# A change to a kernel

A Trainium2 kernel in raw Bass. Each change is traced through the code before it is run; then its result is given, and at the end why.

## The inputs

From the reference program:

~~~python
kernel_name = 'mk_macaron_d1_jaxref_r4_a49bb4'
_drawn_inputs = setup_inputs
def setup_inputs(seed: int=0):
    np.random.seed(seed)
    _w = jnp.asarray
    def _L0_attn_setup():
        import jax, jax.numpy as jnp
        import numpy as np
        B, T, D, H = (4, 512, 256, 16)
        HD = D // H
        EPS = 1e-05
        NEG = 10000000000.0
        key = jax.random.key(seed)
        k1, k2, k3 = jax.random.split(key, 3)
        return {'target': jax.random.normal(k1, (B, T, D), dtype=jnp.float32), 'w_qkv': jax.random.normal(k2, (D, 3 * D), dtype=jnp.float32) * 0.02, 'w_proj': jax.random.normal(k3, (D, D), dtype=jnp.float32) * (0.02 / np.sqrt(24.0)), 'b_proj': jnp.zeros((D,), dtype=jnp.float32), 'ln_gamma': jnp.ones((D,), dtype=jnp.float32), 'ln_beta': jnp.zeros((D,), dtype=jnp.float32)}
    _L0_attn_in = _L0_attn_setup()
    def _L0_ffn_setup():
        import jax, jax.numpy as jnp
        import numpy as np
        B, T, D_IN, D_OUT = (4, 512, 256, 256)
        N_EXPERTS, N_ACTIVE = (8, 2)
        key = jax.random.key(seed)
        k1, k2, k3, k4, k5 = jax.random.split(key, 5)
        s_in = 1.0 / np.sqrt(D_IN)
        x = jax.random.normal(k1, (B, T, D_IN), dtype=jnp.float32)
        w_router = jax.random.uniform(k2, (N_EXPERTS, D_IN), jnp.float32, -s_in, s_in)
        b_router = jax.random.uniform(k3, (N_EXPERTS,), jnp.float32, -s_in, s_in)
        w_experts = jax.random.uniform(k4, (N_EXPERTS, D_OUT, D_IN), jnp.float32, -s_in, s_in)
        b_experts = jax.random.uniform(k5, (N_EXPERTS, D_OUT), jnp.float32, -s_in, s_in)
        return {'x': x, 'w_router': w_router, 'b_router': b_router, 'w_experts': w_experts, 'b_experts': b_experts}
    _L0_ffn_in = _L0_ffn_setup()
    _d = {'L0_attn_target': _L0_attn_in['target'], 'L0_attn_w_qkv': _L0_attn_in['w_qkv'], 'L0_attn_w_proj': _L0_attn_in['w_proj'], 'L0_attn_b_proj': _L0_attn_in['b_proj'], 'L0_attn_ln_gamma': _L0_attn_in['ln_gamma'], 'L0_attn_ln_beta': _L0_attn_in['ln_beta'], 'L0_ffn_w_router': _L0_ffn_in['w_router'], 'L0_ffn_b_router': _L0_ffn_in['b_router'], 'L0_ffn_w_experts': _L0_ffn_in['w_experts'], 'L0_ffn_b_experts': _L0_ffn_in['b_experts']}
    _x0 = _d['L0_attn_target']
    _d['L0_attn_target'] = jax.random.normal(jax.random.fold_in(jax.random.key(seed), 1), (4, 1024, 256), dtype=_x0.dtype)
    del _x0
    return _d
def setup_inputs(seed=0):
    import zlib
    import numpy as np
    out = dict(_drawn_inputs(seed))
    spreads = {'L0_attn_b_proj': (0.0, 0.1),
     'L0_attn_ln_gamma': (1.0, 0.2),
     'L0_attn_ln_beta': (0.0, 0.1)}
    factors = {'L0_attn_w_qkv': 8.0, 'L0_attn_w_proj': 8.0}
    for name, (base, spread) in spreads.items():
        noise = np.random.default_rng([zlib.crc32(name.encode()), seed]).standard_normal(out[name].shape)
        drawn = base * np.exp(spread * noise) if base else spread * noise
        out[name] = jnp.asarray(drawn.astype(out[name].dtype))
    for name, factor in factors.items():
        out[name] = (out[name] * factor).astype(out[name].dtype)
    return out
~~~

## The kernel

This version passes the check below. Parts that the changes do not touch are left out, as marked.

~~~python
from contextlib import ExitStack
import concourse.bass as bass
import numpy as np
from concourse import mybir
F32 = mybir.dt.float32
F32R = mybir.dt.float32r
BF16 = mybir.dt.bfloat16
ALU = mybir.AluOpType
ACT = mybir.ActivationFunctionType
AX = mybir.AxisListType
ds = bass.ds
P = 128
BATCH, SEQ, D = 4, 1024, 256
TOK = BATCH * SEQ
NT = TOK // P
DK = D // P
NE = 8
HEADS, HD = 16, 16
CH = 512
TPC = CH // P
NCH = TOK // CH
EPS = 1e-5
GH = 4
HGS = HEADS // GH
NG = BATCH * HGS
KT = SEQ // P
# ... lines 27 to 35 left out
def at(events):
    return max(events, 0) + CREDIT if isinstance(events, int) else events + CREDIT
# ... lines 38 to 47 left out
def build(nc, x, w_qkv, w_proj, b_proj, ln_gamma, ln_beta, w_router, b_router, w_experts, b_experts, out):
# ... lines 49 to 60 left out
    s.b_proj, s.ln_gamma, s.ln_beta = (row.rearrange("(a d) -> a d", a=1).broadcast_to([P, D])
                                       for row in (b_proj, ln_gamma, ln_beta))
    with ExitStack() as ctx:
        def sb(name, shape, dt=F32, scope=ctx):
            return scope.enter_context(nc.sbuf_tensor(name, shape, dt))
        s.xs = sb("xs", [P, NT, D])
        s.ln2 = sb("ln2", [P, NT, 2])
# ... lines 68 to 71 left out
        s.gamma = sb("gamma", [P, D])
# ... lines 73 to 75 left out
        s.before = sb("before", [P, TPC * NE, NE])
# ... lines 77 to 81 left out
        with ExitStack() as early:
            s.wqk = [sb(f"wqk{n}", [P, DK, 2 * D], F32R, early) for n in range(2)]
            s.wv = sb("wv", [P, DK, D], F32, early)
            ffn_phase(nc, s, True)
        ffn_phase(nc, s, False)
def ffn_phase(nc, s, first):
    with ExitStack() as ctx:
# ... lines 89 to 112 left out
        q.normed_stats, q.normed_aggr, q.std_done = sem("normed_stats"), sem("normed_aggr"), sem("std_done")
        q.rstd_done, q.norm_ready, q.xh_ready = sem("rstd_done"), sem("norm_ready"), sem("xh_ready")
# ... lines 115 to 120 left out
        q.apart = sem("apart")
        if first:
            q.st2, q.aggr2, q.std2, q.rstd2, q.norm2 = sem("st2"), sem("aggr2"), sem("std2"), sem("rstd2"), sem("norm2")
# ... lines 124 to 127 left out
        else:
            q.num_loaded0, q.num_loaded1, q.att_ready = sem("num_loaded0"), sem("num_loaded1"), sem("att_ready")
            q.proj_bank, q.resid_ready, q.resid_bias, q.xa_ready = sem("proj_bank"), sem("resid_ready"), sem("resid_bias"), sem("xa_ready")
            q.st3, q.aggr3, q.std3, q.rstd3, q.norm3 = sem("st3"), sem("aggr3"), sem("std3"), sem("rstd3"), sem("norm3")
            q.y_ready, q.scaled, q.x_shifted, q.x2_ready = sem("y_ready"), sem("scaled"), sem("x_shifted"), sem("x2_ready")
            q.written = sem("written")
        if not first:
# ... lines 135 to 139 left out
            xb = sb("xb", [P, TPC, D])
            xa = sb("xa", [P, TPC, D])
            yn = sb("yn", [P, TPC, D])
            yg = sb("yg", [P, TPC, D])
            st3, mv3, std3, ln3 = sb("st3", [P, TPC, 6]), sb("mv3", [P, TPC, 2]), sb("std3", [P, TPC, 1]), sb("ln3", [P, TPC, 2])
        st = sb("st", [P, TPC, 6])
        mv = sb("mv", [P, TPC, 2])
        std = sb("std", [P, TPC, 1])
        ln = sb("ln", [P, TPC, 2])
# ... lines 149 to 159 left out
        ybias = [sb(f"ybias{pair}", [P, 2, D]) for pair in range(2)]
# ... lines 161 to 167 left out
        if first:
# ... lines 169 to 172 left out
            st2, mv2, std2 = sb("st2", [P, TPC, 6]), sb("mv2", [P, TPC, 2]), sb("std2", [P, TPC, 1])
            xh2 = sb("xh2", [P, TPC, D])
            xt2 = sb("xt2", [P, DK, CH])
            xt2r = [sb(f"xt2r{n}", [P, DK, CH], F32R) for n in range(2)]
            part = [sb(f"part{n}", [P, 3, CH], BF16) for n in range(4)]
            rest = [sb(f"rest{n}", [P, CH]) for n in range(2)]
        pairs = 2
        last_slot = NCH if first else NCH - 1
        def slots(engine, slot):
            slot(0, 0, 0)
            with engine.Fori(0, pairs) as i:
                for u in range(1, 3):
                    slot(2 * i + u, u % 2, i + u // 2)
            for c in range(1 + 2 * pairs, last_slot + 1):
                slot(c, c % 2, c // 2)
        def exists(c):
# ... lines 189 to 195 stand in the diff
            dve.wait_ge(n_st, at(m + 1))
            dve.sem_inc(q.apart, 1)
# ... lines 198 to 203 stand in the diff
            dve.scalar_tensor_tensor(out=out_ln[:, :, 1:2], in0=mv_[:, :, 0:1], scalar=-1.0, in1=out_ln[:, :, 0:1],
                                     op0=ALU.mult, op1=ALU.mult).then_inc(n_rd, 1)
        def std_of(act, m, mv_, std_, n_ag, n_sd):
            act.wait_ge(n_ag, at(m + 1))
            act.activation(std_[:], mv_[:, :, 1:2], ACT.Sqrt, bias=s.eps[:, 0:1]).then_inc(n_sd, 1)
        def normalize(act, dst, src, ln_, done):
            for t in range(TPC):
                last = act.activation(dst[:, t, :], src(t), ACT.Identity, scale=ln_(t, 0), bias=ln_(t, 1))
            last.then_inc(done, 1)
        def row(c, t):
            return ds(TPC * c + t, 1)
        def xs_tile(m):
            return lambda t: s.xs[:, row(m, t), :].rearrange("p a d -> p (a d)")
        def ln2_of(m):
            return lambda t, n: s.ln2[:, row(m, t), n:n + 1].rearrange("p a b -> p (a b)")
        def transpose_chunk(dst, src):
            for h in range(DK):
                for t in range(TPC):
                    last = nc.tensor.transpose(dst[h][:, t * P:(t + 1) * P], src[:, t, h * P:(h + 1) * P], s.ident[:])
# ... lines 223 to 239 left out
        with nc.Block() as block:
            @block.sync
            def _(sp):
                if first:
                    def load_x(n, lo, hi):
                        sp.dma_start(s.xs[:, lo * TPC:hi * TPC, :], s.x_in[:, lo * TPC:hi * TPC, :]).then_inc(q.x_in[n], 16)
# ... lines 246 to 251 left out
                for one in every if first else every + a.every:
                    sp.sem_inc(one, CREDIT)
                if first:
# ... lines 255 to 263 left out
                    sp.dma_start(s.gamma[:], s.ln_gamma).then_inc(q.later_in, 16)
                    sp.dma_start(s.beta[:], s.ln_beta).then_inc(q.later_in, 16)
                def load_attention(m, par):
# ... lines 267 to 270 left out
                    for h in range(DK):
                        rows = s.att_rec[h * KT:(h + 1) * KT, cols].unsqueeze(1).broadcast_to([KT, HD, CH])
                        sp.dma_start(rec[par][:, h, :], rows).then_inc(loaded, 16)
                def store_parts(m):
                    for j in range(4):
                        dst = (s.q_parts, s.k_parts)[j // 2]
                        sp.wait_ge(q.qk_lo, at(4 * m + j + 1))
                        sp.dma_start(dst[:, (j % 2) * P:(j % 2 + 1) * P, ds(CH * m, CH)].rearrange("a p n -> p a n"),
                                     part[j][:]).then_inc(q.stored[j], 16)
                def slot(c, par, nth):
                    if first:
                        if exists(c - 1):
                            store_parts(c - 1)
                    else:
                        if exists(c + 3):
                            load_attention(c + 3, 1 - par)
                        sp.wait_ge(q.x_ready, at(TPC * c + TPC))
# ... lines 288 to 301 stand in the diff
                if first:
                    sp.wait_ge(q.later_in, 16 * 4)
                    for j in range(4):
                        sp.wait_ge(q.stored[j], at(16 * NCH))
                else:
                    sp.wait_ge(q.written, at(16 * NCH))
            @block.gpsimd
            def _(pool):
                if first:
                    pool.memset(s.ident[:], 0.0).then_inc(q.consts, 1)
                    pool.memset(s.before[:], 1.0).then_inc(q.consts, 1)
                    pool.memset(s.eps[:], EPS).then_inc(q.consts, 1)
                    pool.wait_ge(q.consts, 3)
# ... lines 315 to 323 left out
                def add_tiles(c, which):
                    for t in which:
                        pool.wait_ge(q.combined, at(8 * (TPC * c + t) + 8))
                        pool.sem_inc(q.apart, 1)
                        pool.tensor_tensor(s.xs[:, row(c, t), :].rearrange("p a d -> p (a d)"), acc[t % 2][0][:],
                                           acc[t % 2][1][:], ALU.add).then_inc(q.x_ready, 1)
# ... lines 330 to 334 left out
                def add_bias(m):
                    pool.wait_ge(q.resid_ready, at(m + 1))
                    pool.wait_ge(q.xa_ready, at(2 * m))
                    wide = s.bproj[:].unsqueeze(1).broadcast_to([P, TPC, D])
                    pool.tensor_tensor(residb[:], resid[:], wide, ALU.add).then_inc(q.resid_bias, 1)
                def shift_x(m):
                    pool.wait_ge(q.x2_ready, at(m))
                    pool.sem_inc(q.apart, 1)
                    pool.tensor_tensor(xb[:], s.xs[:, tiles(m), :], s.beta[:].unsqueeze(1).broadcast_to([P, TPC, D]),
                                       ALU.add).then_inc(q.x_shifted, 1)
                def affine_add(m):
                    pool.wait_ge(q.y_ready, at(m + 1))
                    pool.tensor_tensor(yg[:], yn[:], s.gamma[:].unsqueeze(1).broadcast_to([P, TPC, D]),
                                       ALU.mult).then_inc(q.scaled, 1)
                    pool.wait_ge(q.scaled, at(m + 1))
                    pool.wait_ge(q.x_shifted, at(m + 1))
                    pool.sem_inc(q.apart, 1)
                    pool.tensor_tensor(s.xs[:, tiles(m), :], yg[:], xb[:], ALU.add).then_inc(q.x2_ready, 1)
                def slot(c, par, nth):
                    if first:
                        if exists(c):
                            add_tiles(c, range(TPC))
                        if exists(c - 1):
                            low_parts(c - 1)
                    else:
                        if exists(c + 2):
                            affine_add(c + 2)
                        add_tiles(c, (0, 1))
                        if exists(c + 3):
                            add_bias(c + 3)
                            shift_x(c + 3)
                        add_tiles(c, (2, 3))
                if first:
                    clear_masks()
                else:
# ... lines 370 to 385 stand in the diff
            @block.scalar
            def _(act):
                def weights_hi(banks):
                    for k in banks:
                        act.wait_ge(q.w_turned, k + 1)
                        if k == 0:
                            src, dst = ring[0][:, 0:DK * NE], s.wr[0][:].rearrange("p k e -> p (k e)")
                        else:
                            n, half = divmod(k - 1, DK)
                            src, dst = ring[k % 4][:], s.we[0][:, half, n * CH:(n + 1) * CH]
                        act.activation(dst, src, ACT.Copy).then_inc(q.w_hi, 1)
                def split_hi(m, par):
                    act.wait_ge(q.turned, at(m + 1))
                    act.wait_ge(q.ffn_bank, at(16 * (m - 1)))
# ... lines 400 to 409 left out
                def bias_out(c, pair):
                    act.wait_ge(q.bias_done, at(2 * c + pair + 1))
                    act.wait_ge(q.combined, at(8 * (TPC * (c - 1) + 2 * pair + 2)))
                    act.activation(ybias[pair][:].rearrange("p t d -> p (t d)"), pb[:], ACT.Copy).then_inc(q.bias_ready, 1)
                def norm(m):
                    std_of(act, m, mv, std, q.normed_aggr, q.std_done)
                    act.wait_ge(q.norm_ready, at(m + 1))
                    act.wait_ge(q.turned, at(m))
                    act.sem_inc(q.apart, 1)
                    normalize(act, xh, xs_tile(m), lambda t, n: ln[:, t, n:n + 1], q.xh_ready)
                def norm2(m):
                    std_of(act, m, mv2, std2, q.aggr2, q.std2)
                    act.wait_ge(q.norm2, at(m + 1))
                    act.wait_ge(q.turned2, at(m))
                    act.sem_inc(q.apart, 1)
                    normalize(act, xh2, xs_tile(m), ln2_of(m), q.xh2_ready)
# ... lines 426 to 434 left out
                def v_out(m):
                    for pair in range(2):
                        act.wait_ge(q.v_bank, at(2 * m + pair + 1))
                        act.sem_inc(q.apart, 1)
                        act.activation(s.v_all[:, ds(TPC * m + 2 * pair, 2), :], pt[pair][:].rearrange("p (t d) -> p t d", d=D),
# ... lines 440 to 447 left out
                def residual(m):
                    act.wait_ge(q.resid_bias, at(m))
                    act.sem_inc(q.apart, 1)
                    normalize(act, resid, xs_tile(m), ln2_of(m), q.resid_ready)
                def norm3(m):
                    std_of(act, m, mv3, std3, q.aggr3, q.std3)
                    act.wait_ge(q.norm3, at(m + 1))
                    act.wait_ge(q.scaled, at(m))
                    normalize(act, yn, lambda t: xa[:, t, :], lambda t, n: ln3[:, t, n:n + 1], q.y_ready)
                def slot(c, par, nth):
                    if exists(c):
                        bias_out(c, 0)
                    if first and exists(c - 1):
                        norm2(c - 1)
                    if not first and exists(c + 2):
                        norm3(c + 2)
# ... lines 464 to 483 left out
                if first:
# ... lines 485 to 488 left out
                    act.dma_start(s.wv[:], s.w_v).then_inc(q.v_in, 16)
                    act.wait_ge(q.consts, 3)
                    weights_hi((0,))
                    norm(0)
                    weights_hi(range(1, 5))
                    split_hi(0, 0)
                    weights_hi(range(5, WBANKS))
                    act.wait_ge(q.router_in, 2 * 16)
                    act.sem_inc(q.apart, 1)
                    logits_out(0)
                    act.wait_ge(q.qk_in, 16)
                    act.activation(s.wqk[0][:], wqk_in, ACT.Copy).then_inc(q.wqk_hi, 1)
                    norm(1)
# ... lines 502 to 515 stand in the diff
                            split_hi(0, 0)
                        if (early, block) == (0, 11):
                            logits_out(0)
                    a.scalar(act, lead)
                    norm(1)
                    mask_out(0, 0)
                    residual(2)
                slots(act, slot)
            @block.tensor
            def _(pe):
                def turn(m):
                    pe.wait_ge(q.xh_ready, at(m + 1))
                    if first:
                        pe.wait_ge(q.v_ready, at(2 * (m - 2)))
# ... lines 530 to 539 left out
                def turn_logits(m):
                    pe.wait_ge(q.logits_ready, at(m + 1))
                    pe.sem_inc(q.apart, 1)
# ... lines 543 to 550 left out
                def bias(c, par, pair):
                    pe.wait_ge(q.maskt_ready, at(c + 1))
                    pe.wait_ge(q.bias_ready, at(2 * c + pair))
                    for i in range(2):
                        last = nc.tensor.matmul(pb[:, i * D:(i + 1) * D], mask_t[par][:], s.bias_rows[:, 2 * pair + i, :],
# ... lines 556 to 565 left out
                    pe.wait_ge(q.v_ready, at(2 * m))
                    transpose_chunk(pt, xh2).then_inc(q.turned2, 1)
                def values(m):
                    pe.wait_ge(q.hi2_ready, at(m + 1))
                    for pair in range(2):
                        for i in range(2):
                            for h in range(DK):
                                t = 2 * pair + i
                                last = nc.tensor.matmul(pt[pair][:, i * D:(i + 1) * D], xt2[:, h, t * P:(t + 1) * P],
                                                        s.wv[:, h, :], start=(h == 0), stop=(h == DK - 1))
                        last.then_inc(q.v_bank, 1)
                def queries_keys(m, c):
                    pe.wait_ge(q.lo2_ready, at(m + 1))
                    for j in range(4):
# ... lines 580 to 590 stand in the diff
                                last = nc.tensor.matmul(pt[pair][:, i * D:(i + 1) * D], att[par][:, h, t * P:(t + 1) * P],
                                                        s.wp[:, h, :], start=(h == 0), stop=(h == DK - 1))
                        last.then_inc(q.proj_bank, 1)
                def slot(c, par, nth):
                    if not first and exists(c + 2):
                        project(c + 2, par)
                    if exists(c):
                        bias(c, par, 0)
                        experts(c, par, 0)
                    if exists(c + 1):
                        turn(c + 1)
                    if exists(c):
                        experts(c, par, 1)
                    if exists(c + 1):
# ... lines 605 to 636 left out
                if first:
                    pe.wait_ge(q.consts, 4)
                    turn_weights(range(5))
                    turn(0)
                    turn_weights(range(5, WBANKS))
                    pe.wait_ge(q.w_lo, 1)
                    router(0, 0)
                    turn_logits(0)
                    turn_mask(0, 0)
                    pe.wait_ge(q.bias_placed, 16 * 3 * TPC)
                    pe.wait_ge(q.w_lo, WBANKS)
                    pe.wait_ge(q.v_in, 16)
                    pe.wait_ge(q.wqk_lo, 1)
                else:
# ... lines 651 to 659 stand in the diff
                            router(0, 0)
                        if (early, block) == (0, 11):
                            turn_logits(0)
                    a.tensor(pe, lead)
                    turn_mask(0, 0)
                    pe.wait_ge(a.expd, at(a.nexp * NG))
                    pe.wait_ge(a.o_copied, at(2 * NG))
                slots(pe, slot)
            @block.vector
            def _(dve):
                def weights_lo(banks):
                    for k in banks:
                        dve.wait_ge(q.w_hi, k + 1)
                        if k == 0:
                            src = ring[0][:, 0:DK * NE]
                            hi, lo = (w[:].rearrange("p k e -> p (k e)") for w in s.wr)
                        else:
                            n, half = divmod(k - 1, DK)
                            src = ring[k % 4][:]
                            hi, lo = (w[:, half, n * CH:(n + 1) * CH] for w in s.we)
                        dve.tensor_tensor(lo, src, hi.bitcast(F32), ALU.subtract).then_inc(q.w_lo, 1)
                def bias_parts():
                    dve.wait_ge(q.bias_in, 16)
                    dve.tensor_copy(be_part[:, 0, :], be_in[:]).then_inc(q.bias_step, 1)
                    dve.wait_ge(q.bias_step, 1)
                    dve.tensor_tensor(be_rest[:], be_in[:], be_part[:, 0, :], ALU.subtract).then_inc(q.bias_step, 1)
                    dve.wait_ge(q.bias_step, 2)
                    dve.tensor_copy(be_part[:, 1, :], be_rest[:]).then_inc(q.bias_step, 1)
                    dve.wait_ge(q.bias_step, 3)
                    dve.tensor_tensor(be_part[:, 2, :], be_rest[:], be_part[:, 1, :], ALU.subtract).then_inc(q.bias_step, 1)
                def norm(m):
                    if first and isinstance(m, int) and m <= 2:
                        dve.wait_ge(q.x_in[m], 16)
                        dve.sem_inc(q.apart, 1)
# ... lines 694 to 706 stand in the diff
                        dve.tensor_tensor(xt[par][1][:, h, :], pt[h][:], xt[par][0][:, h, :].bitcast(F32),
                                          ALU.subtract).then_inc(q.lo_ready, 1)
                def split2(m):
                    dve.wait_ge(q.hi2_ready, at(m + 1))
                    dve.wait_ge(q.qk_bank, at(4 * m))
                    dve.tensor_tensor(xt2r[1][:], xt2[:], xt2r[0][:].bitcast(F32), ALU.subtract).then_inc(q.lo2_ready, 1)
                def ranks(m, par):
                    dve.wait_ge(q.logits_turned, at(m + 1))
                    dve.tensor_copy(logits[:], pr[:, 0:TPC * NE]).then_inc(q.logits_copied, 1)
                    dve.wait_ge(q.logits_copied, at(m + 1))
                    other = logits[:].rearrange("p (t e) -> p t e", e=NE).unsqueeze(2).broadcast_to([P, TPC, NE, NE])
                    own = logits[:].unsqueeze(2).broadcast_to([P, TPC * NE, NE])
                    wide = lambda a: a[:].rearrange("p (t e) f -> p t e f", e=NE)
                    own4 = own.rearrange("p (t e) f -> p t e f", e=NE)
# ... lines 721 to 723 left out
                    dve.tensor_tensor(wins[:], eq[:], s.before[:], ALU.mult).then_inc(q.rank_step, 1)
                    dve.wait_ge(q.rank_step, at(5 * m + 3))
                    dve.tensor_tensor(eq[:], wins[:], gt[:], ALU.add).then_inc(q.rank_step, 1)
                    dve.wait_ge(q.rank_step, at(5 * m + 4))
                    dve.tensor_reduce(rank[:], eq[:], AX.X, ALU.add).then_inc(q.rank_step, 1)
# ... lines 729 to 731 left out
                    copies = rank[:].rearrange("p (t e) -> p t e", e=NE).unsqueeze(2).broadcast_to([P, TPC, 3, NE])
                    dve.tensor_scalar(mask[par][:, :, 0:3 * NE].rearrange("p t (a e) -> p t a e", e=NE), copies,
                                      2.0, 0.5, ALU.is_lt, ALU.mult).then_inc(q.mask_ready, 1)
                def combine(c, par, t):
                    done = 8 * (TPC * c + t)
                    for n in range(4):
# ... lines 738 to 742 left out
                        for i in range(2):
# ... lines 744 to 747 left out
                            else:
                                base = (ybias[t // 2][:, t % 2, :], xs_tile(c)(t))[i]
                            dve.scalar_tensor_tensor(out=a[:], in0=ring[n][:, i * D:(i + 1) * D],
                                                     scalar=mask[par][:, t, 2 * n + i:2 * n + i + 1], in1=base,
                                                     op0=ALU.mult, op1=ALU.add).then_inc(q.combined, 1)
                def qk_rests(m):
                    for j in range(4):
                        dve.wait_ge(q.qk_hi, at(4 * m + j + 1))
                        dve.wait_ge(q.qk_lo, at(4 * m + j - 1))
                        dve.tensor_tensor(rest[j % 2][:], ring[j][:], part[j][:, 0, :], ALU.subtract).then_inc(q.qk_rest, 1)
                def attended(m, par, nth):
                    dve.wait_ge((q.num_loaded0, q.num_loaded1)[par], at(16 * 3 * (nth + 1)))
                    dve.wait_ge(q.proj_bank, at(2 * (m - 1)))
                    dve.tensor_tensor(att[par][:], num[par][:], rec[par][:], ALU.mult).then_inc(q.att_ready, 1)
                def add_residual(m):
                    dve.wait_ge(q.resid_bias, at(m + 1))
                    dve.wait_ge(q.y_ready, at(m))
                    for pair in range(2):
                        dve.wait_ge(q.proj_bank, at(2 * m + pair + 1))
# ... lines 767 to 778 stand in the diff
                        split_lo(c + 1, 1 - par)
                    if exists(c):
                        combine(c, par, 1)
                    if not first and exists(c + 3):
                        attended(c + 3, 1 - par, nth + 1 + par)
                    if exists(c):
                        combine(c, par, 2)
                    if exists(c + 1):
                        ranks(c + 1, 1 - par)
                    if first and exists(c - 1):
# ... lines 789 to 794 stand in the diff
                        qk_rests(c - 1)
# ... lines 796 to 801 stand in the diff
                    weights_lo(range(5))
                    split_lo(0, 0)
                    weights_lo(range(5, WBANKS))
                    ranks(0, 0)
# ... lines 806 to 811 stand in the diff
                            last = dve.tensor_scalar(dst[:, t, :], src(t), ln_[:, t, 0:1], ln_[:, t, 1:2], ALU.mult, ALU.add)
# ... lines 813 to 845 stand in the diff
        for lo in range(0, (i + 1) * P, CH):
            width = min(CH, (i + 1) * P - lo)
            yield i, lo, width, CH // width, lo + width == (i + 1) * P
def key_blocks():
    for half in range(SEQ // CH):
        for j in range((half + 1) * CH // P):
            start = max(0, j * P - half * CH)
            yield j, half, start, CH - start
def max_units():
    return [(i, lo, width, range(c, c + hp), diagonal) for i, lo, width, hp, diagonal in query_blocks()
            for c in range(0, GH, hp)]
def exp_units():
    return [[range(c, c + CH // width) for c in range(0, GH, CH // width)] for _, _, _, width in key_blocks()]
def attention(nc, s, ctx):
# ... lines 860 to 864 left out
    early = 9
# ... lines 866 to 902 left out
    apart = sem("apart")
# ... lines 904 to 914 left out
    def lead_step(lead, g, block):
        if isinstance(g.n, int) and g.n >= NG - 2:
            lead(NG - 1 - g.n, block)
    def stream(g):
        rest = [(g + 1, n) for n in range(early, len(munits))] if exists(g + 1) else []
        new = [(g + 2, n) for n in range(early)] if exists(g + 2) else []
        turn = [(g + 1, None)] if exists(g + 1) else []
        return rest + new[:3] + turn + new[3:]
    first_stream = ([(Group(0, 0), n) for n in range(len(munits))] + [(Group(0, 1), n) for n in range(3)] + [(Group(0, 0), None)]
                    + [(Group(0, 1), n) for n in range(3, early)])
    def place(g, n):
        return nmax + early + nmax * g.n + n, (early + n) % 3
# ... lines 927 to 930 left out
    def sync(sp, lead):
# ... lines 932 to 949 left out
            for c in range(GH):
                sp.dma_start(s.att_num[ds(head + c * HD, HD), ds(tok, SEQ)],
                             oev[g.u][SLOT * c:SLOT * c + HD, :]).then_inc(stored[g.u], 16)
                sp.dma_start(den[g.u][SLOT * c:SLOT * (c + 1), :],
                             oev[g.u][SLOT * c + HD:SLOT * c + HD + 1, :]).then_inc(den_placed[g.u], 16)
        def store_inverse(g):
            tok = (g.n // HGS) * SEQ
            sp.wait_ge(inverted, at(g.n + 1))
            for c in range(GH):
                dst = s.att_rec[ds((g.n % HGS) * GH + c, 1), ds(tok, SEQ)].rearrange("a (p n) -> (a p) n", p=SLOT)
                sp.dma_start(dst, rcp[g.u][SLOT * c:SLOT * (c + 1), :]).then_inc(rec_stored[g.u], 16)
        load(Group(0, 0))
        load(Group(0, 1))
        place_maxima(Group(0, 0))
# ... lines 964 to 975 stand in the diff
        for u in range(3):
            sp.wait_ge(stored[u], at(16 * GH * len(range(u, NG, 3))))
            sp.wait_ge(rec_stored[u], at(16 * GH * len(range(u, NG, 3))))
    def gpsimd(pool, lead):
        def copy_values(g):
            src = s.v_all[:, ds((g.n // HGS) * KT, KT), ds((g.n % HGS) * (GH * HD), GH * HD)]
            pool.tensor_copy(vs[g.u][:, :, :, 0:HD], src.rearrange("p j (c r) -> p j c r", r=HD)).then_inc(v_copied, 1)
        pool.memset(masked_b[:], 0.0).then_inc(consts, 1)
        pool.wait_ge(consts, at(1))
        pool.affine_select(out=masked_b[:], in_=masked_b[:], compare_op=ALU.is_ge, fill=MASKED, base=0,
                           pattern=[[-1, P]], channel_multiplier=1).then_inc(consts, 1)
        pool.wait_ge(consts, at(2))
        for u in range(3):
            pool.memset(vs[u][:, :, :, HD:SLOT], 1.0).then_inc(vones, 1)
# ... lines 990 to 993 left out
        def slot(g):
            for b, (j, half, start, width) in enumerate(keys):
                if b in sel_blocks:
                    pool.wait_ge(expd, at(nexp * g.n + unit0[b + 1]))
                    pool.sem_inc(apart, 1)
# ... lines 999 to 1004 left out
                lead_step(lead, g, b)
        slots(pool, slot)
    def scalar(act, lead):
# ... lines 1008 to 1015 left out
        def slot(g):
            for b, (j, half, start, width) in enumerate(keys):
                for n, heads in enumerate(eunits[b]):
# ... lines 1019 to 1023 left out
                    act.activation(probs[b % 3][:, heads[0]:heads[0] + hp, 0:width],
                                   es[exp_bank(g, unit)][:, 0:hp * width].rearrange("p (h w) -> p h w", w=width),
                                   ACT.Exp, scale=SCALE).then_inc(expd, 1)
# ... lines 1027 to 1030 left out
                lead_step(lead, g, b)
        slots(act, slot)
        copy_out(Group(0, 0) + (NG - 1), 1)
    def tensor(pe, lead):
# ... lines 1035 to 1082 left out
        def slot(g):
            lead_step(lead, g, -1)
            entries = list(enumerate(stream(g)))
            tail = 5
            per = max(0, len(entries) - tail) / nexp
            for b in range(nkb):
                for n in range(len(eunits[b])):
                    exp_unit(g, b, n)
                    due = len(stream(g)) - tail - int(per * (nexp - unit0[b] - n - 1))
# ... lines 1092 to 1098 left out
                lead_step(lead, g, b)
# ... lines 1100 to 1103 left out
    def vector(dve, lead):
# ... lines 1105 to 1124 left out
            dve.tensor_reduce(dst, ms[bank][:, 0:len(heads) * width].rearrange("p (h w) -> p h w", w=width), AX.X,
                              ALU.max, negate=True).then_inc(mread, 1)
            if n == len(munits) - 1:
                dve.wait_ge(mread, at(position + 1))
                late = neg1[g.u][:, :, CH // P:KT]
                dve.tensor_tensor(late, late, neg2[g.u][:], ALU.min).then_inc(mfinal, 1)
        for position, entry in enumerate(first_stream):
            max_entry(entry, position, position % 3)
        def invert(g):
            dve.wait_ge(den_placed[g.u], at(16 * GH * (g.turn + 1)))
            dve.wait_ge(rec_stored[g.u], at(16 * GH * g.turn))
            dve.reciprocal(rcp[g.u][:], den[g.u][:]).then_inc(inverted, 1)
        def slot(g):
            for at, entry in enumerate(stream(g)):
# ... lines 1139 to 1148 stand in the diff
    a.nexp, a.v_copied, a.mread, a.expd, a.o_copied, a.stored, a.rec_stored = nexp, v_copied, mread, expd, o_copied, stored, rec_stored
    a.max_banks = place(Group(0, 0) + (NG - 2), len(stream(Group(0, 0) + (NG - 2))) - 1)[0] + 1
    a.sync, a.gpsimd, a.scalar, a.tensor, a.vector = sync, gpsimd, scalar, tensor, vector
    return a
INPUTS = ("L0_attn_target", "L0_attn_w_qkv", "L0_attn_w_proj", "L0_attn_b_proj", "L0_attn_ln_gamma", "L0_attn_ln_beta",
          "L0_ffn_w_router", "L0_ffn_b_router", "L0_ffn_w_experts", "L0_ffn_b_experts")
def kernel(**inputs):
    import numpy as np
    import concourse.bacc as bacc
    from concourse.bass_utils import run_bass_kernel_spmd
    nc = bacc.Bacc("TRN2", target_bir_lowering=False, num_devices=1)
    arrays, args = {}, []
    for name in INPUTS:
        a = np.ascontiguousarray(inputs[name])
# ... lines 1163 to 1168 left out
~~~

## The check

Each version is built for the chip and then run in the instruction-level simulator with its race detector on. The run must end, and the outputs must be finite and agree with the reference within bounds. A version can fail by a data race, a semaphore race, a deadlock, NaN or inf, wrong values, a read of memory that it has not written, or a refusal by the build. The simulator fills memory that was never written with NaN and refuses most reads of bytes that still belong to an earlier tile. The race detector takes semaphore waits and drains, with what follows from them, as order. Queue order serves between TensorE's matmuls and transposes, except in the row-tile case below; on another engine it does not order a compute instruction's write after an earlier compute instruction's read, whatever the distance. It also counts as data races, when nothing orders them, two engines on one PSUM bank and 32-partition quadrant, reads included; two matmuls from different row tiles of one tiling mode into one bank and quadrant; and two Pool instructions in which different Q7 cores both read or both write the same 16 partitions, the cores being counted from each operand's start partition. A wait on an engine's compute instruction covers its earlier compute instructions. Most reads of SBUF or PSUM bytes last written under another tensor's name are refused, padding included.

## Change 1, to the kernel above

~~~diff
--- before.py
+++ after.py
@@ -189,7 +189,7 @@
             return not isinstance(c, int) or 0 <= c < NCH
         def tiles(c):
             return ds(TPC * c, TPC)
-        def norm_stats(dve, src, m, st_, mv_, std_, out_ln, n_st, n_ag, n_sd, n_rc, n_rd):
+        def norm_stats(dve, src, m, st_, mv_, n_st, n_ag):
             for t in range(TPC):
                 last = dve.bn_stats(st_[:, t, :], src(t))
             last.then_inc(n_st, 1)
@@ -198,6 +198,7 @@
             for t in range(TPC):
                 last = dve.bn_aggr(mv_[:, t, :], st_[:, t, :])
             last.then_inc(n_ag, 1)
+        def norm_scale(dve, m, mv_, std_, out_ln, n_sd, n_rc, n_rd):
             dve.wait_ge(n_sd, at(m + 1))
             dve.reciprocal(out_ln[:, :, 0:1], std_[:]).then_inc(n_rc, 1)
             dve.wait_ge(n_rc, at(m + 1))
@@ -288,14 +289,14 @@
                         sp.dma_start(s.out[:, tiles(c), :], s.xs[:, tiles(c), :]).then_inc(q.written, 16)
                 if not first:
                     def lead(early, block):
-                        if early == 1:
+                        if (early, block) == (1, 0):
                             sp.wait_ge(a.v_copied, at(NG))
                             for u in range(3):
                                 sp.wait_ge(a.stored[u], at(16 * GH * HGS))
                                 sp.wait_ge(a.rec_stored[u], at(16 * GH * HGS))
                             load_attention(0, 0)
                             load_attention(1, 1)
-                        else:
+                        if (early, block) == (0, -1):
                             load_attention(2, 0)
                     a.sync(sp, lead)
                 slots(sp, slot)
@@ -370,16 +371,16 @@
                     def lead(early, block):
                         if (early, block) == (0, 2):
                             clear_masks()
-                        if (early, block) == (1, 9):
-                            add_bias(0)
+                        if (early, block) == (1, 4):
                             pool.wait_ge(a.expd, at(a.nexp * (NG - 2)))
                             shift_x(0)
+                        if (early, block) == (1, 6):
+                            add_bias(0)
                         if (early, block) == (0, 4):
                             add_bias(1)
-                        if (early, block) == (0, 8):
+                        if (early, block) == (0, 6):
                             shift_x(1)
                     a.gpsimd(pool, lead)
-                    affine_add(1)
                     add_bias(2)
                     shift_x(2)
                 slots(pool, slot)
@@ -502,14 +503,14 @@
                     mask_out(0, 0)
                 else:
                     def lead(early, block):
-                        if (early, block) == (1, 8):
+                        if (early, block) == (1, 5):
                             act.wait_ge(a.v_copied, at(NG))
                             residual(0)
-                        if (early, block) == (0, 1):
+                        if (early, block) == (0, 3):
                             residual(1)
                         if (early, block) == (0, 2):
                             std_of(act, 0, mv3, std3, q.aggr3, q.std3)
-                        if (early, block) == (0, 6):
+                        if (early, block) == (0, 7):
                             std_of(act, 0, mv, std, q.normed_aggr, q.std_done)
                             std_of(act, 1, mv3, std3, q.aggr3, q.std3)
                         if (early, block) == (0, 9):
@@ -580,11 +581,11 @@
                         ring_wait(pe, c, 16 + j)
                         pair_product(ring[j][:], s.wqk, slice(j * P, (j + 1) * P), xt2r, slice(0, CH),
                                      True).then_inc(q.qk_bank, 1)
-                def project(m, par):
+                def project(m, par, pairs=(0, 1)):
                     pe.wait_ge(q.att_ready, at(m + 1))
                     pe.wait_ge(q.lo_ready, at(2 * (m - 1) if not isinstance(m, int) or m > 1 else 0))
                     pe.wait_ge(q.xa_ready, at(2 * m))
-                    for pair in range(2):
+                    for pair in pairs:
                         for i in range(2):
                             for h in range(DK):
                                 t = 2 * pair + i
@@ -651,9 +652,13 @@
                     def lead(early, block):
                         if (early, block) == (0, -1):
                             pe.wait_ge(a.mread, at(a.max_banks))
-                            project(0, 0)
+                            project(0, 0, (0,))
+                        if (early, block) == (0, 0):
+                            project(0, 0, (1,))
+                        if (early, block) == (0, 3):
+                            project(1, 1, (0,))
                         if (early, block) == (0, 4):
-                            project(1, 1)
+                            project(1, 1, (1,))
                         if (early, block) == (0, 8):
                             turn(0)
                         if (early, block) == (0, 10):
@@ -694,13 +699,14 @@
                     if not first:
                         dve.wait_ge(q.x2_ready, at(m + 1))
                         dve.sem_inc(q.apart, 1)
-                    norm_stats(dve, xs_tile(m), m, st, mv, std, ln, q.normed_stats, q.normed_aggr, q.std_done,
-                               q.rstd_done, q.norm_ready)
+                    norm_stats(dve, xs_tile(m), m, st, mv, q.normed_stats, q.normed_aggr)
+                def scale(m):
+                    norm_scale(dve, m, mv, std, ln, q.std_done, q.rstd_done, q.norm_ready)
                 def norm2(m):
                     dve.wait_ge(q.x_ready, at(TPC * m + TPC))
                     dve.sem_inc(q.apart, 1)
-                    norm_stats(dve, xs_tile(m), m, st2, mv2, std2, s.ln2[:, tiles(m), :], q.st2, q.aggr2, q.std2,
-                               q.rstd2, q.norm2)
+                    norm_stats(dve, xs_tile(m), m, st2, mv2, q.st2, q.aggr2)
+                    norm_scale(dve, m, mv2, std2, s.ln2[:, tiles(m), :], q.std2, q.rstd2, q.norm2)
                 def split_lo(m, par):
                     for h in range(DK):
                         dve.wait_ge(q.hi_ready, at(2 * m + h + 1))
@@ -767,12 +773,15 @@
                         dve.tensor_tensor(xa[:, 2 * pair:2 * pair + 2, :], pt[pair][:].rearrange("p (t d) -> p t d", d=D),
                                           residb[:, 2 * pair:2 * pair + 2, :], ALU.add).then_inc(q.xa_ready, 1)
                     dve.wait_ge(q.xa_ready, at(2 * m + 2))
-                    norm_stats(dve, lambda t: xa[:, t, :], m, st3, mv3, std3, ln3, q.st3, q.aggr3, q.std3, q.rstd3, q.norm3)
+                    norm_stats(dve, lambda t: xa[:, t, :], m, st3, mv3, q.st3, q.aggr3)
+                def scale3(m):
+                    norm_scale(dve, m, mv3, std3, ln3, q.std3, q.rstd3, q.norm3)
                 def slot(c, par, nth):
                     if first and exists(c - 1):
                         norm2(c - 1)
                     if not first and exists(c + 2):
                         add_residual(c + 2)
+                        scale3(c + 2)
                     if exists(c):
                         combine(c, par, 0)
                     if exists(c + 1):
@@ -789,6 +798,7 @@
                         split2(c - 1)
                     if exists(c + 2):
                         norm(c + 2)
+                        scale(c + 2)
                     if exists(c):
                         combine(c, par, 3)
                     if first and exists(c - 1):
@@ -796,6 +806,7 @@
                 if first:
                     bias_parts()
                     norm(0)
+                    scale(0)
                     dve.wait_ge(q.consts, 5)
                     dve.sem_inc(q.apart, 1)
                     dve.tensor_copy(s.ident_b[:], s.ident[:]).then_inc(q.consts, 1)
@@ -806,6 +817,7 @@
                     dve.wait_ge(q.wqk_hi, 1)
                     dve.tensor_tensor(s.wqk[1][:], wqk_in, s.wqk[0][:].bitcast(F32), ALU.subtract).then_inc(q.wqk_lo, 1)
                     norm(1)
+                    scale(1)
                 else:
                     def scale_tiles(dst, src, ln_, done):
                         for t in range(TPC):
@@ -813,33 +825,39 @@
                         last.then_inc(done, 1)
                     def sublayer(m):
                         dve.wait_ge(q.norm3, at(m + 1))
-                        dve.wait_ge(q.scaled, at(m))
+                        dve.wait_ge(q.x2_ready, at(m))
+                        dve.sem_inc(q.apart, 1)
                         scale_tiles(yn, lambda t: xa[:, t, :], ln3, q.y_ready)
+                        dve.wait_ge(q.y_ready, at(m + 1))
+                        dve.tensor_tensor(yg[:], yn[:], s.gamma[:].unsqueeze(1).broadcast_to([P, TPC, D]),
+                                          ALU.mult).then_inc(q.scaled, 1)
+                        dve.wait_ge(q.scaled, at(m + 1))
+                        dve.wait_ge(q.x_shifted, at(m + 1))
+                        dve.sem_inc(q.apart, 1)
+                        dve.tensor_tensor(s.xs[:, tiles(m), :], yg[:], xb[:], ALU.add).then_inc(q.x2_ready, 1)
                     def lead(early, block):
-                        if (early, block) == (1, 0):
+                        if (early, block) == (1, 22):
                             dve.wait_ge(a.v_copied, at(NG))
                             attended(0, 0, 0)
                             attended(1, 1, 0)
                         if (early, block) == (0, 0):
                             add_residual(0)
+                            scale3(0)
                             sublayer(0)
-                            dve.wait_ge(q.y_ready, at(1))
-                            dve.tensor_tensor(yg[:], yn[:], s.gamma[:].unsqueeze(1).broadcast_to([P, TPC, D]),
-                                              ALU.mult).then_inc(q.scaled, 1)
-                            dve.wait_ge(q.scaled, at(1))
-                            dve.wait_ge(q.x_shifted, at(1))
-                            dve.sem_inc(q.apart, 1)
-                            dve.tensor_tensor(s.xs[:, tiles(0), :], yg[:], xb[:], ALU.add).then_inc(q.x2_ready, 1)
                             norm(0)
                             add_residual(1)
+                            scale(0)
+                            dve.wait_ge(q.norm_ready, at(1))
                             scale_tiles(xh, xs_tile(0), ln, q.xh_ready)
+                            scale3(1)
                             sublayer(1)
                             split_lo(0, 0)
+                            attended(2, 0, 1)
                         if (early, block) == (0, 2):
                             ranks(0, 0)
                             norm(1)
+                            scale(1)
                     a.vector(dve, lead)
-                    attended(2, 0, 1)
                 slots(dve, slot)
 def query_blocks():
     for i in range(KT):
@@ -964,12 +982,13 @@
         def slot(g):
             if exists(g + 2):
                 load(g + 2)
+            lead_step(lead, g, -1)
             if exists(g + (-1)):
                 store(g + (-1))
                 store_inverse(g + (-1))
+            lead_step(lead, g, 0)
             if exists(g + 1):
                 place_maxima(g + 1)
-            lead_step(lead, g, 0)
         slots(sp, slot)
         store(Group(0, 0) + (NG - 1))
         store_inverse(Group(0, 0) + (NG - 1))
@@ -1139,10 +1158,11 @@
                 max_entry(entry, *place(g, at))
                 if at == 16 and exists(g + (-1)):
                     invert(g + (-1))
-            lead_step(lead, g, 0)
+                lead_step(lead, g, at)
+            if not stream(g):
+                lead_step(lead, g, 0)
             if not stream(g) and exists(g + (-1)):
                 invert(g + (-1))
-            lead_step(lead, g, 1)
         slots(dve, slot)
         lead(0, 2)
         invert(Group(0, 0) + (NG - 1))
~~~

### Trace

1. Hunks in order.
 - `norm_stats` is cut into `norm_stats` (bn_stats, bn_aggr) and `norm_scale` (reciprocal, then product into `out_ln`).
 - Sync lead: loads of chunks 0 and 1 at (1,0), chunk 2 at (0,-1).
 - Pool lead: `shift_x(0)` at (1,4), `add_bias(0)` at (1,6), `shift_x(1)` at (0,6); `affine_add(1)` removed.
 - Scalar lead: `residual(0)` at (1,5), `residual(1)` at (0,3), two `std_of` at (0,7).
 - `project` takes `pairs`; tensor lead spreads it over (0,-1), (0,0), (0,3), (0,4), banks `pt[0]`, `pt[1]`.
 - Vector: `scale`, `scale3` follow their stats; `sublayer` now also makes `yg` and `s.xs`; `attended(0)`, `attended(1)` at (1,22), `attended(2)` inside (0,0).
 - Attention sync slot: lead steps at -1 and 0, both before `place_maxima(g + 1)`.
 - Attention vector slot: lead step after every stream entry, or once with 0 if the stream is empty.

2. Is every call of the cut function paired? First phase: `norm(0)`/`scale(0)`, `norm(1)`/`scale(1)`, slot `norm(c+2)`/`scale(c+2)`; `norm2` calls both. Second phase: `add_residual(0)`/`scale3(0)`, `norm(0)`..`scale(0)`, `add_residual(1)`..`scale3(1)`, `norm(1)`/`scale(1)`, slot pairs. Each once, in chunk order, so counts `at(m + 1)` stay right.

3. Does (1,22) occur? Query units: 1+2+4+4+5+6+8+8 = 38. For g=14, `rest` has 38-9 = 29 entries, `new` is empty, `turn` has 1: 30 entries, indices 0 to 29. Index 22 occurs once. For g=15 the stream is empty, so `lead_step(lead, g, 0)` runs (0,0) once; `lead(0, 2)` follows the slots. The loop name `at` hides the function only in that `slot`, which calls no `at(...)`; `invert` and the leads use the outer one.

4. Can vector entry 22 of group 14 hang? `attended(0)` needs `num_loaded0` at 48, from sync (1,0). In sync slot 14 this follows `store_inverse(13)`, which needs `inverted` at 14. Vector does `invert(13)` at entry 16, before 22. It precedes `place_maxima(15)`, which would need the last maxima, after entry 22. The waits `stored[u]` at 16*4*4 = 256 mean four groups per u, groups 0 to 11, long issued. `v_copied` at NG depends on Pool's copies, whose issue points lie in omitted lines. Printed `copy_values` itself only writes `vs`. No printed line makes it depend on entry 23 or later.

5. Scalar at (1,5) and Pool at (1,6) meet earlier than before. Scalar waits `v_copied` at NG, then `residual(0)` gives `resid_ready`; Pool at block 6 waits for that. Could Pool's copy for group 15 come after its block 6? The call is left out; `vs[g.u]` has three slots, which permits copying two groups ahead, in slot 13, but the printed lines do not settle it. This stays a residual risk.

6. Group 15 chain for chunk 0. PE (0,-1): `att_ready` at 1 comes from entry 22, `mread` at `max_banks` frees the maxima banks; pair 0, then at (0,0) pair 1, each incrementing `proj_bank`. Vector `add_residual(0)` needs `resid_bias` 1 (Pool (1,6)) and `proj_bank` 1, 2. `scale3(0)` needs `std3` 1: scalar (0,2), which waits `aggr3` 1, already issued. `sublayer(0)` needs `x_shifted` 1: Pool (1,4). No cycle.

7. Chunk 1. Scalar (0,3) `residual(1)` waits `resid_bias` 1. Pool (0,4) `add_bias(1)` waits `resid_ready` 2 and `xa_ready` 2, both available. PE (0,3) and (0,4) wait `xa_ready` at 2, so `pt` is not overwritten while read. Vector then runs `norm(0)`, `add_residual(1)`, `scale(0)`; scalar (0,7) waits `normed_aggr` 1, then `aggr3` 2, both issued by vector before `scale(0)` and `scale3(1)` wait. Pool (0,6) `shift_x(1)` needs `x2_ready` 1, from `sublayer(0)`, then feeds `x_shifted` 2.

8. PE (0,8) `turn(0)` waits `xh_ready` 1, which needs scalar (0,7). Scalar block 7 needs PE's score units through block 7, issued before (0,8). Scalar's and PE's later steps then give `hi_ready` for `split_lo(0, 0)`. After that `attended(2, 0, 1)` needs `num_loaded0` at 96. Sync issues that load at (0,-1), before `store(14)` and before `store_inverse(14)`, whose `inverted` 15 comes only after vector's (0,0). The move closes exactly that possible cycle. `load_attention`'s own buffer wait is omitted; its only printed predecessor, `attended(0)`, is finished in group 14. Chunk 2 is batch 1, groups 4 to 7, within the 0 to 11 awaited.

9. Shared small buffers. `bn_aggr` for chunk 1 writes `mv3` after `sublayer(0)` waited `norm3` 1, the completion of the product that reads `mv3`. `scale3(1)` writes `ln3` after waits on `y_ready` 1. `std3` is rewritten by scalar after `aggr3` 2, a later vector instruction than the reciprocal's read. `xa` is rewritten after `add_residual(1)` waits `y_ready` at 1. `scale(0)` waits for `std_done` before reading `std`; the added `norm_ready` wait covers `scale_tiles(xh, ...)` reading `ln`. `scale(1)` rewrites `ln` after `sublayer(1)` waited `y_ready` 2, a later instruction than the read. The Trainium skill's Vector page says DRAIN does not make a same-engine read-after-write safe; each new product-to-reader pair has a wait: `y_ready`, `scaled`, `norm3`, `norm_ready`.

10. `sublayer(1)`: replacing `scaled` by `x2_ready` at 1 covers both the read of `yn` and the read of `yg` by chunk 0. The xs write for tile 1 waits `x_shifted` 2 (Pool's read), and scalar's read in `residual(1)` precedes through `resid_bias` 2.

11. Two engines increment `scaled` and `x2_ready`. Vector gives 1 and 2; Pool's third follows `shift_x(2)`, which waits `x2_ready` at 2. Pool's third `scaled` follows `y_ready` 3, from scalar `norm3(2)`, which waits `scaled` at 2. Increment order is fixed. Pool's rewrites of `yg` and `xb` for chunk 2 also lie after `x2_ready` 2. `norm(1)` waits `x2_ready` 2, now given by vector itself.

12. Is `shift_x(0)` unsafe ahead of `add_bias(0)`? `xb` has its own `sb("xb", ...)`; its first reader waits `x_shifted`. It no longer inherits the `v_copied` order, but it shares no printed bytes with `v_all`. All operands are SBUF, legal for Pool; vector's added ops are SBUF too, and no tensor is added.

13. Forecast. No printed line leads to a fault. The riskiest new access is `attended(2, 0, 1)` inside (0,0), closed by sync's `load_attention(2, 0)` at (0,-1) ahead of `store_inverse(14)`. The main remaining doubt is a deadlock through the unseen place of the last `copy_values`, second a race through an unseen wait. A pass is the likelier result.

Verdict before the run: it passes the check (chance of passing: 77 in 100).

### Result

The version passed the check.

## Why change 1 passed

A near version deadlocked:

~~~text
DeadlockException: Deadlock detected!
simulate(): machine quiescent with 8 timeline(s) still parked — deadlock:
  Core 0: DVE waits for SP, SP waits for DVE.
  The program has branches, so an instruction said to be still to come may never run.
  Core 0: DVE is stuck at I-11675 (EventSemaphore, just before kernel.py:767): c_num_loaded0 (Sem218) is 56 and must be >= 104. SP I-4749 (DMACopy, kernel.py:271) would add 16, but comes 4 instructions after I-4744, where SP is stuck; 5 more instructions would add to it.
[cut]
~~~

From that version to this one:

~~~diff
--- before.py
+++ after.py
@@ -290,5 +290,5 @@
                 if not first:
                     def lead(early, block):
-                        if early == 1:
+                        if (early, block) == (1, 0):
                             sp.wait_ge(a.v_copied, at(NG))
                             for u in range(3):
@@ -297,5 +297,5 @@
                             load_attention(0, 0)
                             load_attention(1, 1)
-                        else:
+                        if (early, block) == (0, -1):
                             load_attention(2, 0)
                     a.sync(sp, lead)
@@ -983,4 +983,5 @@
             if exists(g + 2):
                 load(g + 2)
+            lead_step(lead, g, -1)
             if exists(g + (-1)):
                 store(g + (-1))
~~~

The easiest place to break was `attended(2, 0, 1)`, which the change moves into vector's `(0, 0)` lead. It waits for `num_loaded0` at `at(16 * 3 * 2)`, that is 96 plus the credit, and only sync's `load_attention(2, 0)` supplies the second 48. Vector reaches `invert` for group 14 only after that lead, while sync's `store_inverse(g + (-1))` in slot 15 waits `inverted` at 15. So the load must be issued before that store. The added `lead_step(lead, g, -1)`, placed ahead of `store`, with `if (early, block) == (0, -1):` does this.

The near version had `else:` and only the later lead step, after `store_inverse`. Its message shows the cycle: DVE holds `num_loaded0` at 56 and needs 104. The difference is 48, three DMAs of 16, so 104 is 96 plus a credit of 8, and one load has been counted. The missing DMA "comes 4 instructions after I-4744, where SP is stuck". The message does not name SP's wait; it is likely `inverted` in `store_inverse`, since SP waits for DVE and four DMAs (GH = 4) follow that wait. The deciding rule is from the code: a queue's wait blocks everything issued behind it.

On a chip. No chip run of this version is shown, and a pass in the simulator leaves that open.

The trace in hindsight. Step 8 decided it: it named `num_loaded0` at 96, the load at `(0, -1)` and `inverted` 15 behind vector's `(0, 0)`, the cycle the near version ran into. Steps 4 and 5 rested on left-out lines, the place of Pool's `copy_values` calls, and step 8 on the unseen start of `load_attention`. The pass shows that `v_copied` at NG is reached in the simulator and that no race was detected on the run; where the copies are issued stays unprinted.

To carry over. When a consumer's wait is moved earlier on one queue, check that the producer's issue on the other queue stands ahead of every wait that this consumer's later instructions must satisfy.
